# Reworked operand staging: W1 loaded through the output buffer in ten pieces, block-diagonal copies made in pairs, `xdr` single-buffered, start-up and per-group order revised

A Trainium2 kernel in raw Bass, reviewed for correctness before it was run.

## The reference

~~~python
import numpy as np
import jax
import jax.numpy as jnp
def _softmax(x, axis=-1):
    return jax.nn.softmax(x, axis=axis)
def _gelu(x):
    return jax.nn.gelu(x, approximate=True)
def _silu(x):
    return jax.nn.silu(x)
def _sigmoid(x):
    return jax.nn.sigmoid(x)
def _layernorm(x, axis=-1, eps=1e-05):
    m = jnp.mean(x, axis=axis, keepdims=True)
    v = jnp.var(x, axis=axis, keepdims=True)
    return (x - m) / jnp.sqrt(v + eps)
def _scatter_add(tgt, idx, src, axis=0):
    return tgt.at[idx].add(src)
def _segment_sum(src, seg, n):
    return jax.ops.segment_sum(src, seg, n)
kernel_name = 'mk_rec_standalone_d1_rec_r8_120f6f'
def setup_inputs(seed: int=0):
    np.random.seed(seed)
    _w = jnp.asarray
    def _rec_inputs():
        import jax
        import jax.numpy as jnp
        _rk = jax.random.key(seed)
        r_x = -0.000611745 + 1.00059 * jax.random.normal(jax.random.fold_in(_rk, 1), (2048, 39, 16), jnp.float32)
        return r_x
    r_x = _rec_inputs()
    def _L0_rec_setup():
        import jax, jax.numpy as jnp
        import numpy as np
        key = jax.random.key(seed)
        k1, k2, k3 = jax.random.split(key, 3)
        B, M, D = (512, 39, 16)
        H = [128, 128]
        x = jax.random.normal(k1, (B, M, D), dtype=jnp.float32)
        W0 = jax.random.normal(k2, (1, M * M, H[0]), dtype=jnp.float32) * 0.05
        W1 = jax.random.normal(k3, (1, M * H[0], H[1]), dtype=jnp.float32) * 0.05
        return {'x': x, 'W0': W0, 'W1': W1}
    _L0_rec_all = _L0_rec_setup()
    _L0_rec_in = {k: v for k, v in _L0_rec_all.items() if k in ('W0', 'W1')}
    del _L0_rec_all
    return {'r_x': r_x, 'L0_rec_W0': _L0_rec_in['W0'], 'L0_rec_W1': _L0_rec_in['W1']}
def reference(r_x, L0_rec_W0, L0_rec_W1):
    import jax
    import jax.numpy as jnp
    def _L0_rec_ref(x, W0, W1):
        import jax, jax.numpy as jnp
        import numpy as np
        m = x.shape[1]
        x0 = x
        xk = x
        outs = []
        for W in (W0, W1):
            Hk = xk.shape[1]
            Hn = W.shape[-1]
            Wr = W.reshape(m, Hk, Hn)
            xk = jnp.einsum('bid,bjd,ijh->bhd', x0, xk, Wr)
            outs.append(xk)
        result = jnp.concatenate(outs, axis=1)
        return jnp.sum(result, axis=-1)
    y = _L0_rec_ref(r_x, L0_rec_W0, L0_rec_W1)
    return y
_drawn_inputs = setup_inputs
def setup_inputs(seed=0):
    import zlib
    import numpy as np
    out = dict(_drawn_inputs(seed))
    spreads = {}
    factors = {}
    for name, (base, spread) in spreads.items():
        noise = np.random.default_rng([zlib.crc32(name.encode()), seed]).standard_normal(out[name].shape)
        drawn = base * np.exp(spread * noise) if base else spread * noise
        out[name] = jnp.asarray(drawn.astype(out[name].dtype))
    for name, factor in factors.items():
        out[name] = (out[name] * factor).astype(out[name].dtype)
    return out
~~~

## The kernel before

This version passed the check below.

~~~python
from contextlib import ExitStack
import numpy as np
import concourse.bass as bass
from concourse import mybir
F32 = mybir.dt.float32
F32R = mybir.dt.float32r
ALU = mybir.AluOpType
COPY = mybir.ActivationFunctionType.Copy
SQUARE = mybir.ActivationFunctionType.Square
P = 128
B, M, D = 2048, 39, 16
H = 128
GC = 512
NG = B * D // GC
NT = 6
FULL = NT
TILES = NT + 1
LOADED = range(NT)
LEFT = range(18, 30)
PICKED = range(14, 34)
SUB = 32
LO_ROW = 2 * SUB
NQ = GC // P
BQ = P // D
GB = GC // D
MI = M + 1
CB = 8
NB = CB * GC // D
NCH = NG // CB
IB = MI // CB
CP = CB // 2
DVE_PROD = (0, 2, 3, 5)
DVE_LOW = (0, 2, 3)
POOL_PROD = (1, 4)
POOL_LOW = (1, 4, 5)
PSUM_F = {0: 0, 2: 1, 3: 0}
BEFORE_IN_F = {0: (-1, 3), 2: (-1, 2), 3: (0, 0)}
SBUF_F = {5: 0, 1: 1, 4: 2}
ORDER = (*range(NT), FULL, FULL)
HIGH = (0, 1, 2, 4, 3, 5)
NU = NT // 2
W0_PART = 4
W0_FROM = {0: 1, W0_PART: 2, FULL: 3}
NW = 6
PIECES = -(-M // NW)
def rows_of(s):
    return range(IB * (s - 1), min(IB * s, M))
def piece(p):
    return slice(NW * p, min(NW * p + NW, M))
def pair_slots():
    pairs = [(i, j) for i in range(M) for j in range(i, M) if i != j or i not in LEFT]
    cap = {v: len(range(v, P, M)) * len(LOADED) for v in range(M)}
    held = {v: [] for v in cap}
    def settle(pair, tried):
        for v in pair:
            if v in tried:
                continue
            tried.add(v)
            if len(held[v]) < cap[v]:
                held[v].append(pair)
                return True
            for other in held[v]:
                if settle(other, tried):
                    held[v].remove(other)
                    held[v].append(pair)
                    return True
        return False
    for pair in pairs:
        assert settle(pair, set())
    free = {v: [(t, m) for t in LOADED for m in range(v, P, M)] for v in cap}
    return [(*free[v].pop(), v, i + j - v) for v, got in held.items() for i, j in sorted(got)]
def left_rows(u):
    n = len(PICKED)
    for k, i in enumerate(LEFT):
        yield SUB * u + PICKED.index(i), i, "high"
        yield SUB * u + n + k, i, "weight's low"
        yield LO_ROW + SUB * u + PICKED.index(i), i, "low"
def build(nc, xa, xb, xd, xpairs, w0a, w0b, w1, ident, w1_copy, out):
    with ExitStack() as ctx:
        def sb(name, shape, dt=F32):
            return ctx.enter_context(nc.sbuf_tensor(name, shape, dt))
        def ps(name, shape):
            return ctx.enter_context(nc.psum_tensor(name, shape, F32))
        def sem(name):
            return ctx.enter_context(nc.semaphore(name))
        w0h = sb("w0h", [P, NT, H], F32R)
        w0l = sb("w0l", [P, NT, H], F32R)
        w0q = sb("w0q", [P, 2, H], F32R)
        w1h = sb("w1h", [P, M, H], F32R)
        w1l = sb("w1l", [P, M, H], F32R)
        gh = sb("gh", [P, MI * NB], F32R)
        gl = sb("gl", [P, MI * NB], F32R)
        xs = sb("xs", [P, 2, GC])
        xr = sb("xr", [P, 2, NT, GC])
        xp = sb("xp", [P, GC])
        sq = sb("sq", [P, GC], F32R)
        fs = sb("fs", [P, len(SBUF_F), GC])
        fh = sb("fh", [P, NT, GC], F32R)
        fl = sb("fl", [P, NT, GC], F32R)
        x1 = sb("x1", [P, GC])
        x1th = sb("x1th", [P, NQ, H], F32R)
        x1tl = sb("x1tl", [P, NQ, H], F32R)
        xdr = sb("xdr", [P, 2, NQ, MI])
        xdhl = sb("xdhl", [P, 2, NQ, 2, MI], F32R)
        xbd = sb("xbd", [P, 2, BQ, NQ, 2, MI], F32R)
        outs = sb("outs", [P, 2, NB])
        idn = sb("idn", [P, P])
        acc = ps("acc", [P, GC])
        fin = ps("fin", [P, GC])
        pg = ps("pg", [P, 2, GC])
        turn = ps("turn", [P, GC])
        xl = ps("xl", [P, GC])
        fp = ps("fp", [P, 2, GC])
        w0a_raw = [xr[:, 1, NT - 2 + k, :].rearrange("p (t h) -> p t h", h=H) for k in range(2)]
        w0b_raw = [outs[:, :, :].rearrange("p a b -> p (a b)").rearrange("p (t h) -> p t h", h=H),
                   x1[:, :].rearrange("p (t h) -> p t h", h=H)]
        ident_in = sem("ident_in")
        w0_sum = sem("w0_sum")
        w0_high = sem("w0_high")
        w0_ready = sem("w0_ready")
        xbd_zero = sem("xbd_zero")
        w1_moved = sem("w1_moved")
        w1_in = sem("w1_in")
        w1_high = sem("w1_high")
        w1_ready = sem("w1_ready")
        xs_in = [sem("xs_in0"), sem("xs_in1")]
        xr_in = [[sem(f"xr_in{u}{s}") for s in range(2)] for u in range(NU)]
        xp_in = sem("xp_in")
        xl_ready = sem("xl_ready")
        sq_high = sem("sq_high")
        sq_ready = sem("sq_ready")
        xd_in = [sem("xd_in0"), sem("xd_in1")]
        xd_high = sem("xd_high")
        xd_low = sem("xd_low")
        xbd_in = [sem("xbd_in0"), sem("xbd_in1")]
        prod_dve = sem("prod_dve")
        prod_pool = sem("prod_pool")
        high_done = sem("high_done")
        low_dve = sem("low_dve")
        low_pool = sem("low_pool")
        main_done = sem("main_done")
        x1_ready = sem("x1_ready")
        turned = sem("turned")
        x1t_high = sem("x1t_high")
        x1t_low = sem("x1t_low")
        g_done = sem("g_done")
        g_high = sem("g_high")
        g_low = sem("g_low")
        fin_done = sem("fin_done")
        out1_ready = sem("out1_ready")
        out2_ready = sem("out2_ready")
        outs_dma = sem("outs_dma")
        w0a_in = [sem("w0a_in0"), sem("w0a_in1")]
        w0b_in = [outs_dma, sem("w0b_in1")]
        def tile_n(g, t):
            return TILES * g + t + 1
        def nth_of(tiles, g, t):
            return len(tiles) * g + tiles.index(t) + 1
        def nth(j, gi):
            return CB // 2 * j + gi // 2 + 1
        def f_at(t):
            return fp[:, PSUM_F[t], :] if t in PSUM_F else fs[:, SBUF_F[t], :]
        def wait_product(eng, g, t):
            if t in POOL_PROD:
                eng.wait_ge(prod_pool, nth_of(POOL_PROD, g, t))
            else:
                eng.wait_ge(prod_dve, nth_of(DVE_PROD, g, t))
        def wait_high(eng, g, t):
            eng.wait_ge(high_done, nth_of(HIGH, g, t))
        def wait_low(eng, g, t):
            if t in POOL_LOW:
                eng.wait_ge(low_pool, nth_of(POOL_LOW, g, t))
            else:
                eng.wait_ge(low_dve, nth_of(DVE_LOW, g, t))
        def g_at(g_buf, odd, gi, q):
            bs = slice(q * BQ, (q + 1) * BQ)
            if odd:
                return g_buf.rearrange("p (m i b) -> p m i b", m=CB, b=GB)[:, gi % CB, :, bs]
            return g_buf.rearrange("p (u m r b) -> p m u r b", u=CB, m=CB, b=GB)[:, gi % CB, :, :, bs]
        def g_row(g_buf, odd, i):
            if odd:
                return g_buf.rearrange("p (m i b) -> p i m b", m=CB, b=GB)[:, i, :, :]
            return g_buf.rearrange("p (u m r b) -> p u r m b", u=CB, m=CB, b=GB)[:, i // IB, i % IB, :, :]
        def g_psum(odd, q):
            rows = pg[:, q % 2, :].rearrange("p (b i) -> p b i", b=BQ)[:, :, 0:MI]
            if odd:
                return rows.rearrange("p b i -> p i b")
            return rows.rearrange("p b (u r) -> p u r b", r=IB)
        block = ctx.enter_context(nc.Block())
        @block.sync
        def _(sp):
            def load_x(j, gi):
                sp.dma_start(xs[:, gi % 2, :], xa[CB * j + gi]).then_inc(xs_in[gi % 2], 16)
            def load_right(j, gi, u):
                sp.dma_start(xr[:, gi % 2, 2 * u:2 * u + 2, :], xb[CB * j + gi][:, 2 * u:2 * u + 2, :])\
                  .then_inc(xr_in[u][gi % 2], 16)
            def load_pair(pn):
                sp.dma_start(xp[:, :], xpairs[pn]).then_inc(xp_in, 16)
            def load_xd(g, gi):
                sp.dma_start(xdr[:, gi % 2, :, :], xd[g]).then_inc(xd_in[gi % 2], 16)
            def w0_load(k):
                ts = slice(W0_PART * k, W0_PART * k + W0_PART)
                sp.dma_start(w0a_raw[k], w0a[:, ts, :]).then_inc(w0a_in[k], 16)
                sp.dma_start(w0b_raw[k], w0b[:, ts, :]).then_inc(w0b_in[k], 16)
            def w1_move(p):
                sp.dma_start(w1_copy[:, piece(p), :], w1[:, piece(p), :]).then_inc(w1_moved, 16)
            def w1_load(p):
                sp.wait_ge(w1_moved, 16 * (p + 1))
                if p:
                    sp.wait_ge(w1_in, 16 * p)
                sp.dma_start(w1l[:, piece(p), :].bitcast(F32), w1_copy[:, piece(p), :]).then_inc(w1_in, 16)
            def blocks(g, gi, first):
                if first and gi < 2:
                    sp.wait_ge(xbd_zero, 1)
                else:
                    sp.wait_ge(g_done, NQ * (g - 1))
                s = gi % 2
                for b in range(BQ):
                    rows = slice(D * b, D * b + D)
                    sp.dma_start(xbd[rows, s, b, :, :, :].rearrange("p q s i -> p (q s i)").bitcast(F32),
                                 xdhl[rows, s, :, :, :].rearrange("p q s i -> p (q s i)").bitcast(F32))\
                      .then_inc(xbd_in[s], 16)
            def send(c):
                sp.wait_ge(out1_ready, c + 1)
                sp.wait_ge(out2_ready, c + 1)
                sp.dma_start(out[c], outs[:, :, :]).then_inc(outs_dma, 16)
            def chunk(j, first, second, last):
                for gi in range(CB):
                    g = CB * j + gi
                    more2 = not (last and gi + 2 >= CB)
                    more3 = not (last and gi + 3 >= CB)
                    sp.wait_ge(xd_low, g + 1)
                    if more3:
                        wait_product(sp, g + 1, 0)
                        wait_product(sp, g + 1, 1)
                        load_right(j, gi + 3, 0)
                    blocks(g, gi, first)
                    if more2:
                        load_xd(g + 2, gi)
                    if gi % 2 == 0 and more2:
                        sp.wait_ge(sq_ready, CP * j + gi // 2 + 1)
                        load_pair(CP * j + gi // 2 + 1)
                    if more3:
                        wait_product(sp, g + 1, 3)
                        load_right(j, gi + 3, 1)
                    if first and gi < PIECES:
                        w1_load(gi)
                        if gi + 1 < PIECES:
                            w1_move(gi + 1)
                    if more3:
                        wait_product(sp, g + 1, 4)
                        load_x(j, gi + 3)
                        wait_product(sp, g + 1, 5)
                        load_right(j, gi + 3, 2)
                    if gi == 2 and not (first or second):
                        send(j - 2)
            w0_load(0)
            load_x(0, 0)
            load_right(0, 0, 0)
            w0_load(1)
            load_right(0, 0, 1)
            load_right(0, 0, 2)
            load_pair(0)
            load_xd(0, 0)
            load_xd(1, 1)
            load_x(0, 1)
            load_right(0, 1, 0)
            sp.dma_start(idn[:, :], ident).then_inc(ident_in, 16)
            load_right(0, 1, 1)
            sp.wait_ge(w0_ready, 3)
            load_right(0, 1, 2)
            wait_product(sp, 0, 0)
            wait_product(sp, 0, 1)
            load_right(0, 2, 0)
            wait_product(sp, 0, 3)
            load_right(0, 2, 1)
            wait_product(sp, 0, 4)
            load_x(0, 2)
            wait_product(sp, 0, 5)
            load_right(0, 2, 2)
            w1_move(0)
            chunk(0, True, False, False)
            chunk(1, False, True, False)
            with sp.Fori(2, NCH - 1) as j:
                chunk(j, False, False, False)
            chunk(NCH - 1, False, False, True)
            send(NCH - 2)
            send(NCH - 1)
            sp.wait_ge(outs_dma, 16 * (NCH + 1))
        @block.tensor
        def _(pe):
            def main(j, gi, t, fresh):
                g = CB * j + gi
                if t == 0 and not fresh:
                    pe.wait_ge(x1_ready, g)
                if fresh and t in W0_FROM:
                    pe.wait_ge(w0_ready, W0_FROM[t])
                if t == FULL:
                    if gi % 2 == 0:
                        pe.wait_ge(sq_ready, CP * j + gi // 2 + 1)
                    nc.tensor.matmul(acc[:, :], w0q[:, gi % 2, :], sq[:, :], start=False, stop=True)\
                      .then_inc(main_done, 1)
                    return
                wait_high(pe, g, t)
                wait_low(pe, g, t)
                nc.tensor.matmul(acc[:, :], w0h[:, t, :], fh[:, t, :], start=t == 0, stop=False)
                nc.tensor.matmul(acc[:, :], w0l[:, t, :], fh[:, t, :], start=False, stop=False)
                nc.tensor.matmul(acc[:, :], w0h[:, t, :], fl[:, t, :], start=False, stop=False)\
                  .then_inc(main_done, 1)
            def fill_turn(g, fresh):
                pe.wait_ge(x1_ready, g + 1)
                if fresh:
                    pe.wait_ge(ident_in, 16)
                else:
                    pe.wait_ge(x1t_low, g)
                for q in range(NQ):
                    last = nc.tensor.transpose(turn[:, q * H:(q + 1) * H], x1[:, q * P:(q + 1) * P], idn[:, :])
                last.then_inc(turned, 1)
            def g_tile(j, gi, q, fresh):
                g = CB * j + gi
                s = gi % 2
                if q == 0:
                    pe.wait_ge(x1t_low, g + 1)
                    pe.wait_ge(xbd_in[s], 16 * BQ * nth(j, gi))
                if not (fresh and q < 2):
                    pe.wait_ge(g_low, NQ * g + q - 1)
                o = pg[:, q % 2, :].rearrange("p (b i) -> p b i", b=BQ)[:, :, 0:MI]
                xh, xlo = xbd[:, s, :, q, 0, :], xbd[:, s, :, q, 1, :]
                nc.tensor.matmul(o, x1th[:, q, :], xh, start=True, stop=False)
                nc.tensor.matmul(o, x1th[:, q, :], xlo, start=False, stop=False)
                nc.tensor.matmul(o, x1tl[:, q, :], xh, start=False, stop=True).then_inc(g_done, 1)
            def final(c, odd, rows, fresh):
                if rows[0] == 0:
                    pe.wait_ge(g_low, CB * NQ * (c + 1))
                    if fresh:
                        pe.wait_ge(w1_ready, PIECES)
                    else:
                        pe.wait_ge(out2_ready, c)
                o = fin[:, 0:NB]
                for i in rows:
                    h, lo = g_row(gh, odd, i), g_row(gl, odd, i)
                    nc.tensor.matmul(o, w1h[:, i, :], h, start=i == 0, stop=False)
                    nc.tensor.matmul(o, w1l[:, i, :], h, start=False, stop=False)
                    last = nc.tensor.matmul(o, w1h[:, i, :], lo, start=False, stop=i == M - 1)
                    if i == M - 1:
                        last.then_inc(fin_done, 1)
            def chunk(j, first, second, last, odd):
                for gi in range(CB):
                    g = CB * j + gi
                    fresh = first and gi == 0
                    if not (first and gi < 2):
                        for q in (0, 1):
                            g_tile(j, gi - 2, q, first and gi == 2)
                    main(j, gi, 0, fresh)
                    main(j, gi, 1, fresh)
                    if not (first and gi < 2):
                        for q in (2, 3):
                            g_tile(j, gi - 2, q, False)
                    main(j, gi, 2, fresh)
                    if not fresh:
                        fill_turn(g - 1, first and gi == 1)
                    main(j, gi, 3, fresh)
                    main(j, gi, 4, fresh)
                    main(j, gi, 5, fresh)
                    if gi and not first:
                        final(j - 1, not odd, rows_of(gi), second)
                    if not gi and not (first or second):
                        final(j - 2, odd, rows_of(CB), False)
                    main(j, gi, FULL, fresh)
            chunk(0, True, False, False, False)
            chunk(1, False, True, False, True)
            with pe.Fori(1, NCH // 2 - 1) as pair:
                chunk(2 * pair, False, False, False, False)
                chunk(2 * pair + 1, False, False, False, True)
            chunk(NCH - 2, False, False, False, False)
            chunk(NCH - 1, False, False, True, True)
            for q in (0, 1):
                g_tile(NCH - 1, CB - 2, q, False)
            final(NCH - 2, False, rows_of(CB), False)
            for q in (2, 3):
                g_tile(NCH - 1, CB - 2, q, False)
            fill_turn(NG - 1, False)
            for q in range(NQ):
                g_tile(NCH - 1, CB - 1, q, False)
            final(NCH - 1, True, range(M), False)
        @block.scalar
        def _(act):
            def high(g, t, fresh):
                if not fresh:
                    act.wait_ge(main_done, tile_n(g - 1, t))
                wait_product(act, g, t)
                nc.scalar.activation(fh[:, t, :], f_at(t), COPY).then_inc(high_done, 1)
            def left_out(j, gi, fresh):
                g = CB * j + gi
                act.wait_ge(xs_in[gi % 2], 16 * nth(j, gi))
                if not fresh:
                    act.wait_ge(prod_dve, len(DVE_PROD) * g)
                nc.scalar.activation(xl[:, :], xs[:, gi % 2, :], COPY).then_inc(xl_ready, 1)
            def squares(pn, fresh):
                act.wait_ge(xp_in, 16 * (pn + 1))
                if not fresh:
                    act.wait_ge(main_done, tile_n(2 * pn - 1, FULL))
                nc.scalar.activation(sq[:, :], xp[:, :], SQUARE).then_inc(sq_high, 1)
                act.wait_ge(sq_high, 2 * pn + 1)
                nc.scalar.activation(xp[LO_ROW:P, :], xp[LO_ROW:P, :], SQUARE).then_inc(sq_high, 1)
            def x1_out(g, fresh):
                act.wait_ge(main_done, tile_n(g, FULL))
                if not fresh:
                    act.wait_ge(turned, g)
                nc.scalar.activation(x1[:, :], acc[:, :], COPY).then_inc(x1_ready, 1)
            def xd_split(j, gi, fresh):
                g = CB * j + gi
                act.wait_ge(xd_in[gi % 2], 16 * nth(j, gi))
                if not fresh:
                    act.wait_ge(xbd_in[gi % 2], 16 * BQ * (nth(j, gi) - 1))
                nc.scalar.activation(xdhl[:, gi % 2, :, 0, :], xdr[:, gi % 2, :, :], COPY).then_inc(xd_high, 1)
            def turned_high(g):
                act.wait_ge(turned, g + 1)
                nc.scalar.activation(x1th[:, :, :], turn[:, :].rearrange("p (q h) -> p q h", h=H), COPY)\
                  .then_inc(x1t_high, 1)
            def g_high_part(j, gi, q, odd, held):
                act.wait_ge(g_done, NQ * (CB * j + gi) + q + 1)
                if held is not None:
                    act.wait_ge(out1_ready, held)
                nc.scalar.activation(g_at(gh, odd, gi, q), g_psum(odd, q), COPY).then_inc(g_high, 1)
            def final_out(c):
                act.wait_ge(fin_done, c + 1)
                act.wait_ge(outs_dma, 16 * (c + 1))
                nc.scalar.activation(outs[:, 1, :], fin[:, 0:NB], COPY).then_inc(out2_ready, 1)
            def w1_high_part(p):
                act.wait_ge(w1_in, 16 * (p + 1))
                nc.scalar.activation(w1h[:, piece(p), :], w1l[:, piece(p), :].bitcast(F32), COPY).then_inc(w1_high, 1)
            def chunk(j, first, second, last, odd):
                for gi in range(CB):
                    g = CB * j + gi
                    prev = not (first and gi == 0)
                    prev2 = not (first and gi < 2)
                    more = not (last and gi == CB - 1)
                    was_odd = odd if gi > 1 else not odd
                    if prev:
                        x1_out(g - 1, first and gi == 1)
                    if gi == 1 and not (first or second):
                        final_out(j - 2)
                    if prev2:
                        g_high_part(j, gi - 2, 0, was_odd, j - 1 if gi == 1 else None)
                        g_high_part(j, gi - 2, 1, was_odd, None)
                    if more:
                        high(g + 1, 0, False)
                    if gi % 2 == 0:
                        squares(CP * j + gi // 2, first and gi == 0)
                    if prev2:
                        g_high_part(j, gi - 2, 2, was_odd, None)
                    if more:
                        high(g + 1, 1, False)
                    if prev2:
                        g_high_part(j, gi - 2, 3, was_odd, None)
                    if more:
                        high(g + 1, 2, False)
                    if prev:
                        turned_high(g - 1)
                    if more:
                        xd_split(j, gi + 1, first and gi == 0)
                        high(g + 1, 4, False)
                        high(g + 1, 3, False)
                    if first and 0 < gi <= PIECES:
                        w1_high_part(gi - 1)
                    if more:
                        high(g + 1, 5, False)
                    if not (last and gi + 2 >= CB):
                        left_out(j, gi + 2, False)
            act.wait_ge(w0_sum, 1)
            nc.scalar.activation(w0h[:, 0:W0_PART, :], w0a_raw[0], COPY).then_inc(w0_high, 1)
            left_out(0, 0, True)
            act.wait_ge(w0_sum, 2)
            nc.scalar.activation(w0h[:, W0_PART:NT, :], w0a_raw[1][:, 0:NT - W0_PART, :], COPY).then_inc(w0_high, 1)
            high(0, 0, True)
            nc.scalar.activation(x1th[:, 0:2, :], w0a_raw[1][:, NT - W0_PART:W0_PART, :], COPY).then_inc(w0_high, 1)
            nc.scalar.activation(w0q[:, :, :], w0b_raw[1][:, NT - W0_PART:W0_PART, :], COPY).then_inc(w0_high, 1)
            high(0, 1, True)
            high(0, 2, True)
            xd_split(0, 0, True)
            high(0, 4, True)
            high(0, 3, True)
            high(0, 5, True)
            left_out(0, 1, False)
            chunk(0, True, False, False, False)
            chunk(1, False, True, False, True)
            with act.Fori(1, NCH // 2 - 1) as pair:
                chunk(2 * pair, False, False, False, False)
                chunk(2 * pair + 1, False, False, False, True)
            chunk(NCH - 2, False, False, False, False)
            chunk(NCH - 1, False, False, True, True)
            x1_out(NG - 1, False)
            g_high_part(NCH - 1, CB - 2, 0, True, None)
            for q in range(1, NQ):
                g_high_part(NCH - 1, CB - 2, q, True, None)
            turned_high(NG - 1)
            final_out(NCH - 2)
            for q in range(NQ):
                g_high_part(NCH - 1, CB - 1, q, True, NCH - 1 if q == 0 else None)
            final_out(NCH - 1)
        @block.vector
        def _(dve):
            def product(j, gi, t, fresh):
                g = CB * j + gi
                if t == DVE_PROD[0]:
                    dve.wait_ge(xl_ready, g + 1)
                dve.wait_ge(xr_in[t // 2][gi % 2], 16 * nth(j, gi))
                dg, dt = BEFORE_IN_F.get(t, (-1, t))
                if not (fresh and dg < 0):
                    wait_low(dve, g + dg, dt)
                nc.vector.tensor_tensor(f_at(t), xl[:, :], xr[:, gi % 2, t, :], ALU.mult).then_inc(prod_dve, 1)
            def low(g, t):
                wait_high(dve, g, t)
                nc.vector.tensor_tensor(fl[:, t, :], f_at(t), fh[:, t, :], ALU.subtract).then_inc(low_dve, 1)
            def squares_low(pn):
                dve.wait_ge(sq_high, 2 * pn + 2)
                nc.vector.tensor_tensor(sq[LO_ROW:P, :], xp[LO_ROW:P, :], sq[LO_ROW:P, :], ALU.subtract)\
                  .then_inc(sq_ready, 1)
            def turned_low(g):
                dve.wait_ge(x1t_high, g + 1)
                nc.vector.tensor_tensor(x1tl[:, :, :], turn[:, :].rearrange("p (q h) -> p q h", h=H),
                                        x1th[:, :, :], ALU.subtract).then_inc(x1t_low, 1)
            def g_low_part(j, gi, q, odd):
                dve.wait_ge(g_high, NQ * (CB * j + gi) + q + 1)
                nc.vector.tensor_tensor(g_at(gl, odd, gi, q), g_psum(odd, q), g_at(gh, odd, gi, q),
                                        ALU.subtract).then_inc(g_low, 1)
            def chunk(j, first, last, odd):
                for gi in range(CB):
                    g = CB * j + gi
                    prev = not (first and gi == 0)
                    prev2 = not (first and gi < 2)
                    more = not (last and gi == CB - 1)
                    was_odd = odd if gi > 1 else not odd
                    if more:
                        product(j, gi + 1, 0, False)
                    if prev2:
                        g_low_part(j, gi - 2, 0, was_odd)
                        g_low_part(j, gi - 2, 1, was_odd)
                    if more:
                        product(j, gi + 1, 2, False)
                        low(g + 1, 0)
                        product(j, gi + 1, 3, False)
                    if gi % 2 == 0:
                        squares_low(CP * j + gi // 2)
                    if prev2:
                        g_low_part(j, gi - 2, 2, was_odd)
                    if more:
                        product(j, gi + 1, 5, False)
                    if prev2:
                        g_low_part(j, gi - 2, 3, was_odd)
                    if more:
                        low(g + 1, 2)
                    if prev:
                        turned_low(g - 1)
                    if more:
                        low(g + 1, 3)
            dve.wait_ge(w0a_in[0], 16)
            dve.wait_ge(w0b_in[0], 16)
            nc.vector.tensor_tensor(w0a_raw[0], w0a_raw[0], w0b_raw[0], ALU.add).then_inc(w0_sum, 1)
            dve.wait_ge(w0_high, 1)
            nc.vector.tensor_tensor(w0l[:, 0:W0_PART, :], w0a_raw[0], w0h[:, 0:W0_PART, :], ALU.subtract)\
              .then_inc(w0_ready, 1)
            dve.wait_ge(w0a_in[1], 16)
            dve.wait_ge(w0b_in[1], 16)
            two = w0a_raw[1][:, 0:NT - W0_PART, :]
            nc.vector.tensor_tensor(two, two, w0b_raw[1][:, 0:NT - W0_PART, :], ALU.add).then_inc(w0_sum, 1)
            product(0, 0, 0, True)
            dve.wait_ge(w0_high, 2)
            nc.vector.tensor_tensor(w0l[:, W0_PART:NT, :], two, w0h[:, W0_PART:NT, :], ALU.subtract)\
              .then_inc(w0_ready, 1)
            product(0, 0, 2, True)
            low(0, 0)
            product(0, 0, 3, True)
            dve.wait_ge(w0_high, 4)
            last_lo = w0b_raw[1][:, NT - W0_PART:W0_PART, :]
            nc.vector.tensor_tensor(last_lo, last_lo, w0q[:, :, :], ALU.subtract).then_inc(w0_sum, 1)
            product(0, 0, 5, True)
            dve.wait_ge(w0_sum, 3)
            nc.vector.tensor_tensor(w0q[:, :, :], last_lo, x1th[:, 0:2, :], ALU.add).then_inc(w0_ready, 1)
            low(0, 2)
            low(0, 3)
            chunk(0, True, False, False)
            chunk(1, False, False, True)
            with dve.Fori(1, NCH // 2 - 1) as pair:
                chunk(2 * pair, False, False, False)
                chunk(2 * pair + 1, False, False, True)
            chunk(NCH - 2, False, False, False)
            chunk(NCH - 1, False, True, True)
            for u in range(NQ):
                g_low_part(NCH - 1, CB - 2, u, True)
            turned_low(NG - 1)
            for u in range(NQ):
                g_low_part(NCH - 1, CB - 1, u, True)
        @block.gpsimd
        def _(pool):
            def product(j, gi, t, fresh):
                g = CB * j + gi
                if t == POOL_PROD[0]:
                    pool.wait_ge(xs_in[gi % 2], 16 * nth(j, gi))
                pool.wait_ge(xr_in[t // 2][gi % 2], 16 * nth(j, gi))
                if not fresh:
                    wait_low(pool, g - 1, t)
                nc.gpsimd.tensor_tensor(f_at(t), xr[:, gi % 2, t, :], xs[:, gi % 2, :], ALU.mult)\
                  .then_inc(prod_pool, 1)
            def low(g, t):
                wait_high(pool, g, t)
                nc.gpsimd.tensor_tensor(fl[:, t, :], f_at(t), fh[:, t, :], ALU.subtract).then_inc(low_pool, 1)
            def xd_split(g, gi):
                pool.wait_ge(xd_high, g + 1)
                nc.gpsimd.tensor_tensor(xdhl[:, gi % 2, :, 1, :], xdr[:, gi % 2, :, :],
                                        xdhl[:, gi % 2, :, 0, :],
                                        ALU.subtract).then_inc(xd_low, 1)
            def w1_low_part(p):
                pool.wait_ge(w1_high, p + 1)
                nc.gpsimd.tensor_tensor(w1l[:, piece(p), :], w1l[:, piece(p), :].bitcast(F32), w1h[:, piece(p), :],
                                        ALU.subtract).then_inc(w1_ready, 1)
            def first_out(c, odd):
                pool.wait_ge(g_low, CB * NQ * (c + 1))
                pool.wait_ge(outs_dma, 16 * (c + 1))
                nc.gpsimd.tensor_tensor(outs[:, 0, :].rearrange("p (m b) -> p m b", m=CB), g_row(gh, odd, M),
                                        g_row(gl, odd, M), ALU.add).then_inc(out1_ready, 1)
            def chunk(j, first, last, odd):
                for gi in range(CB):
                    g = CB * j + gi
                    more = not (last and gi == CB - 1)
                    low(g, 5)
                    if more:
                        product(j, gi + 1, 1, False)
                        product(j, gi + 1, 4, False)
                        low(g + 1, 1)
                        xd_split(g + 1, gi + 1)
                        low(g + 1, 4)
                    if gi == 5 and not first:
                        first_out(j - 1, not odd)
                    if first and 0 < gi <= PIECES:
                        w1_low_part(gi - 1)
            nc.gpsimd.memset(xbd[:, :, :, :, :, :].rearrange("p u b q s i -> p (u b q s i)").bitcast(F32), 0.0)\
              .then_inc(xbd_zero, 1)
            product(0, 0, 1, True)
            product(0, 0, 4, True)
            low(0, 1)
            xd_split(0, 0)
            low(0, 4)
            chunk(0, True, False, False)
            chunk(1, False, False, True)
            with pool.Fori(1, NCH // 2 - 1) as pair:
                chunk(2 * pair, False, False, False)
                chunk(2 * pair + 1, False, False, True)
            chunk(NCH - 2, False, False, False)
            chunk(NCH - 1, False, True, True)
            first_out(NCH - 1, True)
def kernel(r_x, L0_rec_W0, L0_rec_W1):
    import concourse.bacc as bacc
    from concourse.bass_utils import run_bass_kernel_spmd
    x = np.asarray(r_x)
    w0 = np.asarray(L0_rec_W0).reshape(M, M, H)
    w1 = np.asarray(L0_rec_W1).reshape(M, H, H)
    xt = x.transpose(1, 0, 2).reshape(M, NG, GC)
    xa = np.ascontiguousarray(xt[np.arange(P) % M].transpose(1, 0, 2))
    rows = [*PICKED, *LEFT]
    xpairs = np.ascontiguousarray(np.tile(xt[rows].reshape(SUB, NG // 2, 2, GC).transpose(1, 2, 0, 3)
                                          .reshape(NG // 2, 2 * SUB, GC), (1, 2, 1)))
    xo = np.ones((B * D, MI), x.dtype)
    xo[:, 0:M] = x.transpose(0, 2, 1).reshape(B * D, M)
    xd = np.ascontiguousarray(xo.reshape(NG, NQ, P, MI).transpose(0, 2, 1, 3))
    right = np.zeros((FULL, P), np.int64)
    w0a = np.zeros((P, len(ORDER), H), w0.dtype)
    w0b = np.zeros((P, len(ORDER), H), w0.dtype)
    for t, m, i, j in pair_slots():
        w0a[m, ORDER.index(t)] = w0[i, j]
        if i != j:
            w0b[m, ORDER.index(t)] = w0[j, i]
        right[t, m] = j
    for u in range(2):
        for m, i, what in left_rows(u):
            (w0b if what == "weight's low" else w0a)[m, ORDER.index(FULL) + u] = w0[i, i]
    xb = np.ascontiguousarray(xt[right[list(LOADED)]].transpose(2, 1, 0, 3))
    arrays = {
        "xa": xa, "xb": xb, "xd": xd, "xpairs": xpairs,
        "w0a": w0a, "w0b": w0b, "w1": np.ascontiguousarray(w1.transpose(1, 0, 2)),
        "ident": np.eye(P, dtype=np.float32),
    }
    nc = bacc.Bacc("TRN2", target_bir_lowering=False, num_devices=1, dynamic_dma_scratch_size=1024)
    args = [nc.dram_tensor(f"{n}_dram", a.shape, F32, kind="ExternalInput").ap() for n, a in arrays.items()]
    out = nc.dram_tensor("out_dram", (NCH, P, 2, NB), F32, kind="ExternalOutput").ap()
    w1_copy = nc.dram_tensor("w1_copy", (P, M, H), F32, kind="Internal").ap()
    build(nc, *args, w1_copy, out)
    r = run_bass_kernel_spmd(nc, [{f"{n}_dram": a for n, a in arrays.items()}], core_ids=[0])
    got = r.results[0]["out_dram"]
    return np.ascontiguousarray(got.transpose(0, 3, 2, 1)).reshape(B, 2 * H)
~~~

## The change

The change removes the DRAM-to-DRAM bounce of W1. Each four-row piece now lands in `outs`, which is idle until the first result, and ScalarE and GpSimd split it from there into `w1h` and `w1l`. The block-diagonal operand `xbd` is filled by four 32-partition DMAs per group instead of eight 16-partition ones; the host lays out `xd` with zeros so that each copy carries a 2×2 block. `xdr` becomes single-buffered, and the prologue, GpSimd and SP orders are rearranged so that products start earlier and loads are issued sooner.

~~~diff
--- before.py
+++ after.py
@@ -40,14 +40,16 @@
 HIGH = (0, 1, 2, 4, 3, 5)
 NU = NT // 2
 W0_PART = 4
 W0_FROM = {0: 1, W0_PART: 2, FULL: 3}
-NW = 6
+NW = 4
 PIECES = -(-M // NW)
 def rows_of(s):
     return range(IB * (s - 1), min(IB * s, M))
 def piece(p):
     return slice(NW * p, min(NW * p + NW, M))
+def pieces_before(row):
+    return min(-(-row // NW), PIECES)
 def pair_slots():
     pairs = [(i, j) for i in range(M) for j in range(i, M) if i != j or i not in LEFT]
     cap = {v: len(range(v, P, M)) * len(LOADED) for v in range(M)}
     held = {v: [] for v in cap}
@@ -74,9 +76,9 @@
     for k, i in enumerate(LEFT):
         yield SUB * u + PICKED.index(i), i, "high"
         yield SUB * u + n + k, i, "weight's low"
         yield LO_ROW + SUB * u + PICKED.index(i), i, "low"
-def build(nc, xa, xb, xd, xpairs, w0a, w0b, w1, ident, w1_copy, out):
+def build(nc, xa, xb, xd, xpairs, w0a, w0b, w1, ident, out):
     with ExitStack() as ctx:
         def sb(name, shape, dt=F32):
             return ctx.enter_context(nc.sbuf_tensor(name, shape, dt))
         def ps(name, shape):
@@ -100,9 +102,9 @@
         x1 = sb("x1", [P, GC])
         x1th = sb("x1th", [P, NQ, H], F32R)
         x1tl = sb("x1tl", [P, NQ, H], F32R)
         xdr = sb("xdr", [P, 2, NQ, MI])
-        xdhl = sb("xdhl", [P, 2, NQ, 2, MI], F32R)
+        xdhl = sb("xdhl", [P, 2, 2, NQ, 2, MI], F32R)
         xbd = sb("xbd", [P, 2, BQ, NQ, 2, MI], F32R)
         outs = sb("outs", [P, 2, NB])
         idn = sb("idn", [P, P])
         acc = ps("acc", [P, GC])
@@ -118,9 +120,8 @@
         w0_sum = sem("w0_sum")
         w0_high = sem("w0_high")
         w0_ready = sem("w0_ready")
         xbd_zero = sem("xbd_zero")
-        w1_moved = sem("w1_moved")
         w1_in = sem("w1_in")
         w1_high = sem("w1_high")
         w1_ready = sem("w1_ready")
         xs_in = [sem("xs_in0"), sem("xs_in1")]
@@ -128,9 +129,9 @@
         xp_in = sem("xp_in")
         xl_ready = sem("xl_ready")
         sq_high = sem("sq_high")
         sq_ready = sem("sq_ready")
-        xd_in = [sem("xd_in0"), sem("xd_in1")]
+        xd_in = sem("xd_in")
         xd_high = sem("xd_high")
         xd_low = sem("xd_low")
         xbd_in = [sem("xbd_in0"), sem("xbd_in1")]
         prod_dve = sem("prod_dve")
@@ -151,8 +152,11 @@
         out2_ready = sem("out2_ready")
         outs_dma = sem("outs_dma")
         w0a_in = [sem("w0a_in0"), sem("w0a_in1")]
         w0b_in = [outs_dma, sem("w0b_in1")]
+        def w1_raw(p):
+            rows = outs[:, :, :].rearrange("p a b -> p (a b)").rearrange("p (n h) -> p n h", h=H)
+            return rows[:, 0:piece(p).stop - piece(p).start, :]
         def tile_n(g, t):
             return TILES * g + t + 1
         def nth_of(tiles, g, t):
             return len(tiles) * g + tiles.index(t) + 1
@@ -195,31 +199,28 @@
                 sp.dma_start(xr[:, gi % 2, 2 * u:2 * u + 2, :], xb[CB * j + gi][:, 2 * u:2 * u + 2, :])\
                   .then_inc(xr_in[u][gi % 2], 16)
             def load_pair(pn):
                 sp.dma_start(xp[:, :], xpairs[pn]).then_inc(xp_in, 16)
-            def load_xd(g, gi):
-                sp.dma_start(xdr[:, gi % 2, :, :], xd[g]).then_inc(xd_in[gi % 2], 16)
+            def load_xd(g):
+                sp.dma_start(xdr[:, :, :, :], xd[g]).then_inc(xd_in, 16)
             def w0_load(k):
                 ts = slice(W0_PART * k, W0_PART * k + W0_PART)
                 sp.dma_start(w0a_raw[k], w0a[:, ts, :]).then_inc(w0a_in[k], 16)
                 sp.dma_start(w0b_raw[k], w0b[:, ts, :]).then_inc(w0b_in[k], 16)
-            def w1_move(p):
-                sp.dma_start(w1_copy[:, piece(p), :], w1[:, piece(p), :]).then_inc(w1_moved, 16)
             def w1_load(p):
-                sp.wait_ge(w1_moved, 16 * (p + 1))
                 if p:
-                    sp.wait_ge(w1_in, 16 * p)
-                sp.dma_start(w1l[:, piece(p), :].bitcast(F32), w1_copy[:, piece(p), :]).then_inc(w1_in, 16)
+                    sp.wait_ge(w1_ready, p)
+                sp.dma_start(w1_raw(p), w1[:, piece(p), :]).then_inc(w1_in, 16)
             def blocks(g, gi, first):
                 if first and gi < 2:
                     sp.wait_ge(xbd_zero, 1)
                 else:
                     sp.wait_ge(g_done, NQ * (g - 1))
                 s = gi % 2
-                for b in range(BQ):
-                    rows = slice(D * b, D * b + D)
-                    sp.dma_start(xbd[rows, s, b, :, :, :].rearrange("p q s i -> p (q s i)").bitcast(F32),
-                                 xdhl[rows, s, :, :, :].rearrange("p q s i -> p (q s i)").bitcast(F32))\
+                for b in range(0, BQ, 2):
+                    rows = slice(D * b, D * b + 2 * D)
+                    sp.dma_start(xbd[rows, s, b:b + 2, :, :, :].rearrange("p b q s i -> p (b q s i)").bitcast(F32),
+                                 xdhl[rows, s, :, :, :, :].rearrange("p b q s i -> p (b q s i)").bitcast(F32))\
                       .then_inc(xbd_in[s], 16)
             def send(c):
                 sp.wait_ge(out1_ready, c + 1)
                 sp.wait_ge(out2_ready, c + 1)
@@ -228,58 +229,57 @@
                 for gi in range(CB):
                     g = CB * j + gi
                     more2 = not (last and gi + 2 >= CB)
                     more3 = not (last and gi + 3 >= CB)
-                    sp.wait_ge(xd_low, g + 1)
                     if more3:
                         wait_product(sp, g + 1, 0)
-                        wait_product(sp, g + 1, 1)
+                        wait_product(sp, g + 1, 4)
+                        load_x(j, gi + 3)
                         load_right(j, gi + 3, 0)
                     blocks(g, gi, first)
-                    if more2:
-                        load_xd(g + 2, gi)
                     if gi % 2 == 0 and more2:
                         sp.wait_ge(sq_ready, CP * j + gi // 2 + 1)
                         load_pair(CP * j + gi // 2 + 1)
                     if more3:
                         wait_product(sp, g + 1, 3)
                         load_right(j, gi + 3, 1)
-                    if first and gi < PIECES:
-                        w1_load(gi)
-                        if gi + 1 < PIECES:
-                            w1_move(gi + 1)
                     if more3:
-                        wait_product(sp, g + 1, 4)
-                        load_x(j, gi + 3)
                         wait_product(sp, g + 1, 5)
                         load_right(j, gi + 3, 2)
+                    if not (last and gi + 1 >= CB):
+                        sp.wait_ge(xd_low, g + 2)
+                    if more2:
+                        load_xd(g + 2)
+                    if first or second and g + 1 < PIECES:
+                        w1_load(g + 1)
                     if gi == 2 and not (first or second):
                         send(j - 2)
             w0_load(0)
             load_x(0, 0)
             load_right(0, 0, 0)
+            load_right(0, 0, 1)
             w0_load(1)
-            load_right(0, 0, 1)
             load_right(0, 0, 2)
             load_pair(0)
-            load_xd(0, 0)
-            load_xd(1, 1)
+            load_xd(0)
             load_x(0, 1)
             load_right(0, 1, 0)
             sp.dma_start(idn[:, :], ident).then_inc(ident_in, 16)
             load_right(0, 1, 1)
             sp.wait_ge(w0_ready, 3)
             load_right(0, 1, 2)
             wait_product(sp, 0, 0)
-            wait_product(sp, 0, 1)
+            wait_product(sp, 0, 4)
+            load_x(0, 2)
             load_right(0, 2, 0)
             wait_product(sp, 0, 3)
             load_right(0, 2, 1)
-            wait_product(sp, 0, 4)
-            load_x(0, 2)
             wait_product(sp, 0, 5)
             load_right(0, 2, 2)
-            w1_move(0)
+            sp.wait_ge(xd_low, 1)
+            load_xd(1)
+            sp.wait_ge(w0_sum, 1)
+            w1_load(0)
             chunk(0, True, False, False)
             chunk(1, False, True, False)
             with sp.Fori(2, NCH - 1) as j:
                 chunk(j, False, False, False)
@@ -320,9 +320,9 @@
                 g = CB * j + gi
                 s = gi % 2
                 if q == 0:
                     pe.wait_ge(x1t_low, g + 1)
-                    pe.wait_ge(xbd_in[s], 16 * BQ * nth(j, gi))
+                    pe.wait_ge(xbd_in[s], 16 * (BQ // 2) * nth(j, gi))
                 if not (fresh and q < 2):
                     pe.wait_ge(g_low, NQ * g + q - 1)
                 o = pg[:, q % 2, :].rearrange("p (b i) -> p b i", b=BQ)[:, :, 0:MI]
                 xh, xlo = xbd[:, s, :, q, 0, :], xbd[:, s, :, q, 1, :]
@@ -331,12 +331,12 @@
                 nc.tensor.matmul(o, x1tl[:, q, :], xh, start=False, stop=True).then_inc(g_done, 1)
             def final(c, odd, rows, fresh):
                 if rows[0] == 0:
                     pe.wait_ge(g_low, CB * NQ * (c + 1))
-                    if fresh:
-                        pe.wait_ge(w1_ready, PIECES)
-                    else:
+                    if not fresh:
                         pe.wait_ge(out2_ready, c)
+                if fresh:
+                    pe.wait_ge(w1_ready, pieces_before(rows[-1] + IB))
                 o = fin[:, 0:NB]
                 for i in rows:
                     h, lo = g_row(gh, odd, i), g_row(gl, odd, i)
                     nc.tensor.matmul(o, w1h[:, i, :], h, start=i == 0, stop=False)
@@ -409,12 +409,12 @@
                     act.wait_ge(turned, g)
                 nc.scalar.activation(x1[:, :], acc[:, :], COPY).then_inc(x1_ready, 1)
             def xd_split(j, gi, fresh):
                 g = CB * j + gi
-                act.wait_ge(xd_in[gi % 2], 16 * nth(j, gi))
+                act.wait_ge(xd_in, 16 * (g + 1))
                 if not fresh:
-                    act.wait_ge(xbd_in[gi % 2], 16 * BQ * (nth(j, gi) - 1))
-                nc.scalar.activation(xdhl[:, gi % 2, :, 0, :], xdr[:, gi % 2, :, :], COPY).then_inc(xd_high, 1)
+                    act.wait_ge(xbd_in[gi % 2], 16 * (BQ // 2) * (nth(j, gi) - 1))
+                nc.scalar.activation(xdhl[:, gi % 2, :, :, 0, :], xdr[:, :, :, :], COPY).then_inc(xd_high, 1)
             def turned_high(g):
                 act.wait_ge(turned, g + 1)
                 nc.scalar.activation(x1th[:, :, :], turn[:, :].rearrange("p (q h) -> p q h", h=H), COPY)\
                   .then_inc(x1t_high, 1)
@@ -428,9 +428,9 @@
                 act.wait_ge(outs_dma, 16 * (c + 1))
                 nc.scalar.activation(outs[:, 1, :], fin[:, 0:NB], COPY).then_inc(out2_ready, 1)
             def w1_high_part(p):
                 act.wait_ge(w1_in, 16 * (p + 1))
-                nc.scalar.activation(w1h[:, piece(p), :], w1l[:, piece(p), :].bitcast(F32), COPY).then_inc(w1_high, 1)
+                nc.scalar.activation(w1h[:, piece(p), :], w1_raw(p), COPY).then_inc(w1_high, 1)
             def chunk(j, first, second, last, odd):
                 for gi in range(CB):
                     g = CB * j + gi
                     prev = not (first and gi == 0)
@@ -459,29 +459,30 @@
                     if prev:
                         turned_high(g - 1)
                     if more:
                         xd_split(j, gi + 1, first and gi == 0)
+                    if (first or second) and 0 < g <= PIECES:
+                        w1_high_part(g - 1)
+                    if more:
                         high(g + 1, 4, False)
                         high(g + 1, 3, False)
-                    if first and 0 < gi <= PIECES:
-                        w1_high_part(gi - 1)
                     if more:
                         high(g + 1, 5, False)
                     if not (last and gi + 2 >= CB):
                         left_out(j, gi + 2, False)
             act.wait_ge(w0_sum, 1)
             nc.scalar.activation(w0h[:, 0:W0_PART, :], w0a_raw[0], COPY).then_inc(w0_high, 1)
             left_out(0, 0, True)
+            high(0, 0, True)
+            high(0, 1, True)
+            high(0, 2, True)
             act.wait_ge(w0_sum, 2)
             nc.scalar.activation(w0h[:, W0_PART:NT, :], w0a_raw[1][:, 0:NT - W0_PART, :], COPY).then_inc(w0_high, 1)
-            high(0, 0, True)
             nc.scalar.activation(x1th[:, 0:2, :], w0a_raw[1][:, NT - W0_PART:W0_PART, :], COPY).then_inc(w0_high, 1)
             nc.scalar.activation(w0q[:, :, :], w0b_raw[1][:, NT - W0_PART:W0_PART, :], COPY).then_inc(w0_high, 1)
-            high(0, 1, True)
-            high(0, 2, True)
-            xd_split(0, 0, True)
             high(0, 4, True)
             high(0, 3, True)
+            xd_split(0, 0, True)
             high(0, 5, True)
             left_out(0, 1, False)
             chunk(0, True, False, False, False)
             chunk(1, False, True, False, True)
@@ -560,27 +561,27 @@
             nc.vector.tensor_tensor(w0a_raw[0], w0a_raw[0], w0b_raw[0], ALU.add).then_inc(w0_sum, 1)
             dve.wait_ge(w0_high, 1)
             nc.vector.tensor_tensor(w0l[:, 0:W0_PART, :], w0a_raw[0], w0h[:, 0:W0_PART, :], ALU.subtract)\
               .then_inc(w0_ready, 1)
+            product(0, 0, 0, True)
+            low(0, 0)
+            product(0, 0, 2, True)
+            product(0, 0, 3, True)
+            low(0, 2)
             dve.wait_ge(w0a_in[1], 16)
             dve.wait_ge(w0b_in[1], 16)
             two = w0a_raw[1][:, 0:NT - W0_PART, :]
             nc.vector.tensor_tensor(two, two, w0b_raw[1][:, 0:NT - W0_PART, :], ALU.add).then_inc(w0_sum, 1)
-            product(0, 0, 0, True)
+            product(0, 0, 5, True)
             dve.wait_ge(w0_high, 2)
             nc.vector.tensor_tensor(w0l[:, W0_PART:NT, :], two, w0h[:, W0_PART:NT, :], ALU.subtract)\
               .then_inc(w0_ready, 1)
-            product(0, 0, 2, True)
-            low(0, 0)
-            product(0, 0, 3, True)
+            low(0, 3)
             dve.wait_ge(w0_high, 4)
             last_lo = w0b_raw[1][:, NT - W0_PART:W0_PART, :]
             nc.vector.tensor_tensor(last_lo, last_lo, w0q[:, :, :], ALU.subtract).then_inc(w0_sum, 1)
-            product(0, 0, 5, True)
             dve.wait_ge(w0_sum, 3)
             nc.vector.tensor_tensor(w0q[:, :, :], last_lo, x1th[:, 0:2, :], ALU.add).then_inc(w0_ready, 1)
-            low(0, 2)
-            low(0, 3)
             chunk(0, True, False, False)
             chunk(1, False, False, True)
             with dve.Fori(1, NCH // 2 - 1) as pair:
                 chunk(2 * pair, False, False, False)
@@ -607,49 +608,50 @@
                 wait_high(pool, g, t)
                 nc.gpsimd.tensor_tensor(fl[:, t, :], f_at(t), fh[:, t, :], ALU.subtract).then_inc(low_pool, 1)
             def xd_split(g, gi):
                 pool.wait_ge(xd_high, g + 1)
-                nc.gpsimd.tensor_tensor(xdhl[:, gi % 2, :, 1, :], xdr[:, gi % 2, :, :],
-                                        xdhl[:, gi % 2, :, 0, :],
-                                        ALU.subtract).then_inc(xd_low, 1)
+                nc.gpsimd.tensor_tensor(xdhl[:, gi % 2, :, :, 1, :], xdr[:, :, :, :],
+                                        xdhl[:, gi % 2, :, :, 0, :], ALU.subtract).then_inc(xd_low, 1)
             def w1_low_part(p):
                 pool.wait_ge(w1_high, p + 1)
-                nc.gpsimd.tensor_tensor(w1l[:, piece(p), :], w1l[:, piece(p), :].bitcast(F32), w1h[:, piece(p), :],
-                                        ALU.subtract).then_inc(w1_ready, 1)
+                nc.gpsimd.tensor_tensor(w1l[:, piece(p), :], w1_raw(p), w1h[:, piece(p), :], ALU.subtract)\
+                  .then_inc(w1_ready, 1)
             def first_out(c, odd):
                 pool.wait_ge(g_low, CB * NQ * (c + 1))
                 pool.wait_ge(outs_dma, 16 * (c + 1))
                 nc.gpsimd.tensor_tensor(outs[:, 0, :].rearrange("p (m b) -> p m b", m=CB), g_row(gh, odd, M),
                                         g_row(gl, odd, M), ALU.add).then_inc(out1_ready, 1)
-            def chunk(j, first, last, odd):
+            def chunk(j, first, second, last, odd):
                 for gi in range(CB):
                     g = CB * j + gi
                     more = not (last and gi == CB - 1)
-                    low(g, 5)
                     if more:
                         product(j, gi + 1, 1, False)
                         product(j, gi + 1, 4, False)
+                    low(g, 5)
+                    if more:
                         low(g + 1, 1)
                         xd_split(g + 1, gi + 1)
+                    if (first or second) and 0 < g <= PIECES:
+                        w1_low_part(g - 1)
+                    if more:
                         low(g + 1, 4)
                     if gi == 5 and not first:
                         first_out(j - 1, not odd)
-                    if first and 0 < gi <= PIECES:
-                        w1_low_part(gi - 1)
             nc.gpsimd.memset(xbd[:, :, :, :, :, :].rearrange("p u b q s i -> p (u b q s i)").bitcast(F32), 0.0)\
               .then_inc(xbd_zero, 1)
             product(0, 0, 1, True)
+            low(0, 1)
             product(0, 0, 4, True)
-            low(0, 1)
             xd_split(0, 0)
             low(0, 4)
-            chunk(0, True, False, False)
-            chunk(1, False, False, True)
+            chunk(0, True, False, False, False)
+            chunk(1, False, True, False, True)
             with pool.Fori(1, NCH // 2 - 1) as pair:
-                chunk(2 * pair, False, False, False)
-                chunk(2 * pair + 1, False, False, True)
-            chunk(NCH - 2, False, False, False)
-            chunk(NCH - 1, False, True, True)
+                chunk(2 * pair, False, False, False, False)
+                chunk(2 * pair + 1, False, False, False, True)
+            chunk(NCH - 2, False, False, False, False)
+            chunk(NCH - 1, False, False, True, True)
             first_out(NCH - 1, True)
 def kernel(r_x, L0_rec_W0, L0_rec_W1):
     import concourse.bacc as bacc
     from concourse.bass_utils import run_bass_kernel_spmd
@@ -662,9 +664,12 @@
     xpairs = np.ascontiguousarray(np.tile(xt[rows].reshape(SUB, NG // 2, 2, GC).transpose(1, 2, 0, 3)
                                           .reshape(NG // 2, 2 * SUB, GC), (1, 2, 1)))
     xo = np.ones((B * D, MI), x.dtype)
     xo[:, 0:M] = x.transpose(0, 2, 1).reshape(B * D, M)
-    xd = np.ascontiguousarray(xo.reshape(NG, NQ, P, MI).transpose(0, 2, 1, 3))
+    xd = np.zeros((NG, P // (2 * D), 2, D, 2, NQ, MI), x.dtype)
+    for v in range(2):
+        xd[:, :, v, :, v] = xo.reshape(NG, NQ, P // (2 * D), 2, D, MI)[:, :, :, v].transpose(0, 2, 3, 1, 4)
+    xd = xd.reshape(NG, P, 2, NQ, MI)
     right = np.zeros((FULL, P), np.int64)
     w0a = np.zeros((P, len(ORDER), H), w0.dtype)
     w0b = np.zeros((P, len(ORDER), H), w0.dtype)
     for t, m, i, j in pair_slots():
@@ -683,9 +688,8 @@
     }
     nc = bacc.Bacc("TRN2", target_bir_lowering=False, num_devices=1, dynamic_dma_scratch_size=1024)
     args = [nc.dram_tensor(f"{n}_dram", a.shape, F32, kind="ExternalInput").ap() for n, a in arrays.items()]
     out = nc.dram_tensor("out_dram", (NCH, P, 2, NB), F32, kind="ExternalOutput").ap()
-    w1_copy = nc.dram_tensor("w1_copy", (P, M, H), F32, kind="Internal").ap()
-    build(nc, *args, w1_copy, out)
+    build(nc, *args, out)
     r = run_bass_kernel_spmd(nc, [{f"{n}_dram": a for n, a in arrays.items()}], core_ids=[0])
     got = r.results[0]["out_dram"]
     return np.ascontiguousarray(got.transpose(0, 3, 2, 1)).reshape(B, 2 * H)
~~~

## The check

The check is the build for the chip, then a run in the instruction-level simulator with its race detector on. The run must end, and the outputs must be finite and agree with the reference within bounds. The ways it can end:

A. it passes
B. a data race: two accesses to the same memory (SBUF, PSUM or DRAM) that nothing orders, a PSUM bank conflict among them
C. a semaphore race: a wait that different increments can meet, or an increment or clear that is not ordered with a wait and can change what the wait sees
D. deadlock or hang: instructions wait on each other for ever, whether the build finds the cycle, the simulator stops, or the run times out
E. NaN or inf turns up in an output or on the way
F. wrong values: finite, but they differ from the reference by more than the check allows
G. a read of memory that was never written or still holds another tile's data, or an access out of bounds
H. the build refuses the kernel: no space, an operand or instruction that the hardware rules do not allow, or a check of the builder such as low-precision accumulation
I. the chip stops the program with an error

## The review, before the run

Constants: NG=64, NCH=8, CB=8, NQ=4, BQ=8, MI=40, NW=4, PIECES=10.

**`outs` as W1 staging.**
- `outs` first holds `w0b_raw[0]`, which the DVE add reads. SP waits `w0_sum` ≥ 1 before `w1_load(0)`.
- Later loads wait `sp.wait_ge(w1_ready, p)`. GpSimd raises it after its own read, which follows ScalarE's read through `w1_high`. Only one load is in flight, so `w1_in` is unambiguous.
- `first or second and g + 1 < PIECES` parses as `first or (second and ...)`. Chunk 0 loads pieces 1..8 and chunk 1 loads piece 9 at g=8. ScalarE and GpSimd handle pieces 0..9 at g=1..10. The counts match.
- `first_out(0)` writes `outs[:, 0, :]` at g=13, after GpSimd's `w1_low_part(9)` at g=10. Nothing on GpSimd waits `w1_ready` = 10. However, `product(12, 4)` waits `low_pool` for `low(11, 4)`, a later GpSimd instruction than that read, so in-order completion closes the WAR.
- `final_out(0)` waits `fin_done`. PE reaches that only after `w1_ready` ≥ 10 in chunk 1, gi=7.

**W1 on PE.** `pieces_before(rows[-1] + IB)` gives 3, 4, 5, 6, 8, 9, 10 for gi=1..7, against 2, 3, 4, 5, 7, 8, 9 needed. Rows 35..38 run in chunk 2 without a wait and are covered by the 10.

**Possible hang.** SP at the end of iteration g waits for GpSimd's `w1_low_part(g)` in iteration g+1.
- That iteration needs x and right tiles for g+2 (loaded by SP iteration g-1), `load_xd(g + 2)` (issued just before the wait), `xbd_in` of group g (issued in iteration g), and W1 piece g (issued in iteration g-1).
- PE and DVE work of iteration g+1 needs nothing from SP iteration g+1. There is no cycle.

**`xdr`, `xdhl`, `xbd`.**
- The wait at the top of `chunk` is gone. `blocks(g)` is instead covered by the previous iteration's `sp.wait_ge(xd_low, g + 2)`, or by the prologue's `xd_low` ≥ 1 for g=0. Only the last group skips it, and no block follows.
- `load_xd(g + 2)` follows `xd_low` ≥ g+2, so both readers of group g+1 are done.
- `xbd_in` rises 4×16 per group; PE and ScalarE both use `16 * (BQ // 2)`.
- Reuse of `xbd[s]` still waits `g_done` ≥ 4(g-1).
- Host layout: row 32·pair + 16·v + d carries data only in column block v. `rows` spans blocks b and b+1 with b even, so off-diagonal entries are zero. Both sides flatten to 640 elements.

**`xs` and `xr`.** `load_x` waits DVE product 0 (after `xl_ready`, hence ScalarE's read) and GpSimd product 4, which follows product 1. `load_right` for tiles 0–1 has the same cover. Tiles 4–5 wait products 4 and 5.

**Order-based counts.** ScalarE's prologue still runs highs 0,1,2,4,3,5. DVE products run 0,2,3,5 and lows 0,2,3. GpSimd lows run (0,1),(0,4),(0,5),(1,1)..., matching `POOL_LOW`. Moving `low(g, 5)` behind two products touches different `fs` slots.

**Prologue.** `low(0, 2)` needs `high(0, 2)`, which now precedes ScalarE's `w0_sum` ≥ 2 wait. `low(0, 3)` needs work after that wait, and DVE's second add comes earlier. `product(0, 3)` still waits `low(0, 0)` for its shared PSUM bank.

**Build limits.** SBUF per partition comes to 228,096 B. The Trainium skill's SBUF page gives 224 KiB (229,376 B) active; minus the 1,024 B scratch requested, 228,352 B remain. By that count it fits with 256 B spare. The wider split operands have three free dimensions, as the `g_at` operands already do. `load_xd` passes four-dimensional patterns unflattened, but both sides are contiguous per partition and can merge.

**Numerics.** The high/low arithmetic is unchanged, and zeros split into zeros.

Least trust: the 256 B of SBUF margin, then the indirect WAR on `outs` before `first_out(0)`.

A 0.83, B 0.04, C 0.01, D 0.02, E 0.005, F 0.015, G 0.005, H 0.07, I 0.005

Forecast: A.

## The result

The version passed the check. It also gave the right result on a Trainium2 chip.

## Why

No variant with a wait removed is shown. The pass, the chip result and the code carry this account, and every slip described below was not run.

**`outs` as the W1 landing place.** Before the change, each W1 piece landed in its own rows of `w1l`, so a wait on `w1_in` was enough before the next load. Now all ten pieces land on the same bytes. `outs` holds 512 floats per partition, which is exactly four rows of 128, hence `NW = 4`; the last piece has three rows.

The reuse is held by `sp.wait_ge(w1_ready, p)`. GpSimd raises `w1_ready` when its subtract, the last reader, is done. That subtract waited on `w1_high`, so ScalarE's read is done as well. Keeping the old `w1_in` wait would let load p+1 overwrite a piece that is still being split.

**Position of `w1_load` on SP.** At the end of trip g, SP waits for `w1_ready` ≥ g+1, which GpSimd's `w1_low_part(g)` raises in its trip g+1. In GpSimd's code `xd_split` for group g+2 stands before that call. It needs ScalarE's split of group g+2, and so `load_xd(g + 2)`. SP issues this load just before `w1_load(g + 1)`, so no cycle arises. With the two calls swapped, SP would wait for GpSimd, GpSimd for ScalarE, and ScalarE for a load standing behind SP's own wait.

**Single-buffered `xdr`.** `sp.wait_ge(xd_low, g + 2)` proves group g+1 fully split before `load_xd(g + 2)` replaces it. A wait one lower would leave a write beside a read. The same wait also covers `blocks` of the next trip, which is why the wait at the top of the trip could go.

GpSimd raises `xd_low` 64 times: once before the chunks and once for each g from 0 to 62. The last SP trip skips the wait; without the skip it would ask for 65. One `xd_in` semaphore suffices because only one load is in flight.

**Pairwise blocks.** Four DMAs now add 64 per group, and both waiters use `16 * (BQ // 2)`. With `16 * BQ` left on TensorE, the first wait would be 128. That needs the DMAs of group 2, whose `blocks` call waits for `g_done` ≥ 4, which TensorE raises only after its wait. Each 32-row copy also covers the off-diagonal blocks. The host's `xd[:, :, v, :, v]` fills only the matching column block, and the zeros split into zeros.

**W1 on TensorE.** The waits in chunk 1 reach 3, 4, 5, 6, 8, 9, 10. The `+ IB` looks one step ahead, because rows 35 to 38 run in chunk 2 with `fresh` false and no wait of their own. Without it the last wait would be 9 and piece 9 would have no direct wait. Later waits on GpSimd's and ScalarE's counters might still cover it.

**Prologue.** DVE's `product(0, 0, 3, True)` waits for `low(0, 0)`, since both tiles use the same PSUM slot. `low(0, 0)` stands earlier on DVE. In the opposite order DVE would wait for its own later instruction.

**Not settled.** The exact SBUF margin is not printed; the build only shows that the tensors fit. Whether the detector relied on the indirect order before `first_out(0)`, through `low(11, 4)` and `product(12, 4)`, is not shown either.

## On a chip

A simulator pass does not settle the chip's real timing: the Trainium skill's GPSIMD page says consecutive GpSimd instructions are no barrier between its eight cores. Here, by the code, the GpSimd read of `outs` and the later write in `first_out` are each on the same partitions, so no core depends on another's progress. How float32r rounds on silicon rests on nothing shown, beyond the one correct chip result.

## The review in hindsight

The forecast was right. The deciding step was the hang analysis: it named loads that GpSimd's trip g+1 needs before `w1_low_part(g)` and found each of them issued by SP before the wait, with "`load_xd(g + 2)` (issued just before the wait)" as the tight one. The checks of the `xd_low` wait, the `xbd_in` factor and the `w1_ready` thresholds covered other changed waits.

The WAR on `outs` before `first_out(0)` was closed through `product(12, 4)` waiting for `low(11, 4)`, which stands after the read in GpSimd's code, though the review still listed it second under least trust.

One weak spot is real. The "256 B spare" takes the full active size less the requested scratch as the builder's limit, which no line of the code states. It was rightly named as least trusted, and the build accepted the kernel.

## What to carry to other kernels

When separate landing places are merged into one shared buffer, a wait on the previous load's arrival no longer suffices; the next load must wait until every compute engine that reads the previous piece is done with it. When a semaphore wait is added to a queue that also issues loads, list what the signalling engine needs before it signals and check that each load stands ahead of the wait. When the number of DMAs per step changes, recompute every threshold on that semaphore, the last trip included.
